# ScalarE set-up of the row-centred second-layer weights and bias: scratch outputs of the mean reductions

A Trainium2 kernel in raw Bass, reviewed for correctness before it was run.

## The reference

~~~python
import numpy as np
import jax
import jax.numpy as jnp
def _softmax(x, axis=-1):
    return jax.nn.softmax(x, axis=axis)
def _gelu(x):
    return jax.nn.gelu(x, approximate=True)
def _silu(x):
    return jax.nn.silu(x)
def _sigmoid(x):
    return jax.nn.sigmoid(x)
def _layernorm(x, axis=-1, eps=1e-05):
    m = jnp.mean(x, axis=axis, keepdims=True)
    v = jnp.var(x, axis=axis, keepdims=True)
    return (x - m) / jnp.sqrt(v + eps)
def _scatter_add(tgt, idx, src, axis=0):
    return tgt.at[idx].add(src)
def _segment_sum(src, seg, n):
    return jax.ops.segment_sum(src, seg, n)
kernel_name = 'mk_gnn_preln_d1_gnn_r32_d2c505'
def setup_inputs(seed: int=0):
    np.random.seed(seed)
    _w = jnp.asarray
    def _rec_inputs():
        import jax
        import jax.numpy as jnp
        _gk = jax.random.key(seed)
        x = -0.0003713 + 1 * jax.random.normal(jax.random.fold_in(_gk, 1), (50000, 128), jnp.float32)
        src = jax.random.randint(jax.random.fold_in(_gk, 2), (25000,), 0, 50000, jnp.int32)
        dst = jnp.minimum((50000 * jax.random.uniform(jax.random.fold_in(_gk, 3), (25000,)) ** 2.0).astype(jnp.int32), 49999)
        _o = jnp.argsort(dst, stable=True)
        src = src[_o]
        dst = dst[_o]
        edge_attr_128 = 5.93493e-05 + 1.00006 * jax.random.normal(jax.random.fold_in(_gk, 11), (25000, 128), jnp.float32)
        return (x, src, dst, edge_attr_128)
    x, src, dst, edge_attr_128 = _rec_inputs()
    def _L0_gnn_setup():
        import jax, jax.numpy as jnp
        import numpy as np
        N_NODES = 3125
        N_EDGES = 18750
        D = 128
        H = 256
        LN_EPS = 1e-05
        key = jax.random.key(seed)
        ks = jax.random.split(key, 8)
        x = jax.random.normal(ks[0], (N_NODES, D), dtype=jnp.float32)
        edge_index = jax.random.randint(ks[1], (2, N_EDGES), 0, N_NODES, dtype=jnp.int64)
        edge_attr = jax.random.normal(ks[2], (N_EDGES, D), dtype=jnp.float32)
        s1 = 1.0 / np.sqrt(H)
        s2 = 1.0 / np.sqrt(H)
        W1 = jax.random.uniform(ks[3], (H, H), jnp.float32, -s1, s1)
        b1 = jax.random.uniform(ks[4], (H,), jnp.float32, -s1, s1)
        W2 = jax.random.uniform(ks[5], (H, D), jnp.float32, -s2, s2)
        b2 = jax.random.uniform(ks[6], (D,), jnp.float32, -s2, s2)
        ln_gamma = jnp.ones((D,), jnp.float32)
        ln_beta = jnp.zeros((D,), jnp.float32)
        return {'x': x, 'edge_index': edge_index, 'edge_attr': edge_attr, 'W1': W1, 'b1': b1, 'W2': W2, 'b2': b2, 'ln_gamma': ln_gamma, 'ln_beta': ln_beta}
    _L0_gnn_all = _L0_gnn_setup()
    _L0_gnn_in = {k: v for k, v in _L0_gnn_all.items() if k in ('W1', 'b1', 'W2', 'b2', 'ln_gamma', 'ln_beta')}
    del _L0_gnn_all
    return {'x': x, 'src': src, 'dst': dst, 'edge_attr_128': edge_attr_128, 'L0_gnn_W1': _L0_gnn_in['W1'], 'L0_gnn_b1': _L0_gnn_in['b1'], 'L0_gnn_W2': _L0_gnn_in['W2'], 'L0_gnn_b2': _L0_gnn_in['b2'], 'L0_gnn_ln_gamma': _L0_gnn_in['ln_gamma'], 'L0_gnn_ln_beta': _L0_gnn_in['ln_beta']}
def reference(x, src, dst, edge_attr_128, L0_gnn_W1, L0_gnn_b1, L0_gnn_W2, L0_gnn_b2, L0_gnn_ln_gamma, L0_gnn_ln_beta):
    import jax
    import jax.numpy as jnp
    def _L0_gnn_ref(x, edge_index, edge_attr, W1, b1, W2, b2, ln_gamma, ln_beta):
        import jax, jax.numpy as jnp
        import numpy as np
        N_NODES = 3125
        N_EDGES = 18750
        D = 128
        H = 256
        LN_EPS = 1e-05
        i = edge_index[0]
        agg = jax.ops.segment_sum(edge_attr, i, num_segments=x.shape[0])
        h = jnp.concatenate([x, agg], axis=-1)
        h = jax.nn.silu(h @ W1 + b1)
        h = h @ W2 + b2
        mu = jnp.mean(h, axis=-1, keepdims=True)
        var = jnp.mean(jnp.square(h - mu), axis=-1, keepdims=True)
        h = (h - mu) * jax.lax.rsqrt(var + LN_EPS) * ln_gamma + ln_beta
        return h + x
    edge_index = jnp.stack([src, dst])
    h = jnp.maximum(_layernorm(x, axis=-1), 0.0)
    x = x + _L0_gnn_ref(h, edge_index, edge_attr_128, L0_gnn_W1, L0_gnn_b1, L0_gnn_W2, L0_gnn_b2, L0_gnn_ln_gamma, L0_gnn_ln_beta)
    return x
_drawn_inputs = setup_inputs
def setup_inputs(seed=0):
    import zlib
    import numpy as np
    out = dict(_drawn_inputs(seed))
    spreads = {'L0_gnn_ln_gamma': (1.0, 0.2), 'L0_gnn_ln_beta': (0.0, 0.1)}
    factors = {}
    for name, (base, spread) in spreads.items():
        noise = np.random.default_rng([zlib.crc32(name.encode()), seed]).standard_normal(out[name].shape)
        drawn = base * np.exp(spread * noise) if base else spread * noise
        out[name] = jnp.asarray(drawn.astype(out[name].dtype))
    for name, factor in factors.items():
        out[name] = (out[name] * factor).astype(out[name].dtype)
    return out
~~~

## The kernel before

This version failed with a data race:

~~~text
RaceCondition: Single-core race (core 0)
WRITE(junk_w) without proper synchronization with prior op WRITE(junk_w) which is Activation instruction #185, but this WRITE is only synchronized with Activation instructions through #180.
Prior Instruction I-2502 : ACT Activation out=[dt.bfloat16@junk_w_set:[[128, 128], [1, 128]], dt.float32@w2mean_set:[[2, 128], [1, 1]]] in=[dt.float32@w2f_set:[[256, 128], [1, 128]], 0, -0.0078125, 0] func=ActivationFunctionType.Copy 
Current Instruction I-2503 : ACT Activation out=[dt.bfloat16@junk_w_set:[[128, 128], [1, 128]], dt.float32@w2mean_set+1:[[2, 128], [1, 1]]] in=[dt.float32@w2f_set+128:[[256, 128], [1, 128]], 0, -0.0078125, 0] func=ActivationFunctionType.Copy 
~~~

Parts that the change does not touch are left out, as marked.

~~~python
from contextlib import ExitStack
import concourse.bass as bass
from concourse import mybir
F32 = mybir.dt.float32
F32R = mybir.dt.float32r
F16 = mybir.dt.float16
BF16 = mybir.dt.bfloat16
I32 = mybir.dt.int32
U32 = mybir.dt.uint32
ALU = mybir.AluOpType
ACT = mybir.ActivationFunctionType
P = 128
TILES = 8
HALF = TILES // 2
BLOCK = P * TILES
RING = 3
X_RING = 6
X_AHEAD = 4
EPS = 1e-5
STREAMS = 4
PAIRS = 2
CAP = P // PAIRS
BIG = 128.0
BATCH = 7
UNROLL = 4 * BATCH
LAG_TABLE = 2 * BATCH
DVE_RANKS = (2, 9, 16)
LAG_DVE_RANK = 4
RSQRT_SEED = 0x5F3759DF
CUBIC = 0.375 ** 0.5
OUTSIDE = 1 << 20
class Item:
    def __init__(self, n):
        self.n = n
    def plus(self, d):
        return type(self)(self.n + d)
    def ring(self, size):
        return self.n % size
    def number(self, factor=1, more=0):
        return factor * self.n + more
    def group(self, size, factor=1, more=0):
        return factor * (self.n // size) + more
    def exists(self, count):
        return 0 <= self.n < count
    def is_number(self, n):
        return self.n == n
class Block(Item):
    @property
    def j(self):
        return self.ring(RING)
    @property
    def xj(self):
        return self.ring(X_RING)
    def x_lap(self, factor, more=0):
        return self.group(X_RING, factor, more)
    def lap(self, factor, more=0):
        return self.group(RING, factor, more)
    def half(self, c, factor=1, more=0):
        return self.number(2 * factor, factor * c + more)
def at_least(engine, semaphore, value):
    if value > 0:
        engine.wait_ge(semaphore, value)
def gnn_layer(nc, x, src, edge_attr, W1, b1, W2, b2, gamma, beta, out):
    nodes, D = x.shape
    edges = edge_attr.shape[0]
    H = W1.shape[1]
    assert D == P and H == 2 * P and nodes % TILES == 0
    NB = -(-nodes // BLOCK)
    LAST_ROWS = (nodes - (NB - 1) * BLOCK) // TILES
    LAST_PARTS = [rows for rows in (slice(0, LAST_ROWS // 16 * 16), slice(LAST_ROWS // 16 * 16, LAST_ROWS))
                  if rows.start < rows.stop]
    NT = NB * TILES
    EC = -(-edges // P)
    FULL = edges // EC
    REST = edges - FULL * EC
    FIRST_BLOCKS = 3
    SMALLS = 11
    assert all((place + LAG_DVE_RANK) % BATCH == BATCH - 1 for place in DVE_RANKS)
    assert FULL % 16 and FULL > 16 and REST
    assert EC % UNROLL == 0 and UNROLL % STREAMS == 0 and NT <= 512
    GROUP = max(n for n in range(1, 129) if edges % n == 0)
    with ExitStack() as ctx:
        def sb(name, shape, dt):
            return ctx.enter_context(nc.sbuf_tensor(name, shape, dt))
        def psum(name, shape, dt=F32):
            return ctx.enter_context(nc.psum_tensor(name, shape, dt))
        def sem(name):
            return ctx.enter_context(nc.semaphore(name))
        spill = nc.dram_tensor("spill", (NB * BLOCK, D), F32, kind="Internal").ap()
        ident = sb("ident", [P, P], F32)
        ident16 = sb("ident16", [P, P], F16)
        swap16 = sb("swap16", [P, P], F16)
        before = sb("before", [P, P], F16)
        others = sb("others", [P, P], F16)
        zeros16 = sb("zeros16", [P, P], F16)
        iota_tile = sb("iota_tile", [P, NT], F16)
        iota_slot = sb("iota_slot", [P, UNROLL, CAP], F16)
        iota_node = sb("iota_node", [P, P], F32)
        own_node = sb("own_node", [P, NT], F32)
        own_slot = sb("own_slot", [P, 1], F32)
        neg_big = sb("neg_big", [P, 1], F32)
        neg_cap = sb("neg_cap", [P, 1], F32)
        warm = sb("warm", [P, 1], F32)
        zeros_rank = sb("zeros_rank", [P, NT], BF16)
        srci = sb("srci", [P, EC], I32)
        tmp_a = sb("tmp_a", [P, EC], I32)
        tmp_b = sb("tmp_b", [P, EC], I32)
        tmp_c = sb("tmp_c", [P, EC], I32)
        edge_no = sb("edge_no", [P, EC], I32)
        edge_low = sb("edge_low", [P, EC], I32)
        tile_of = sb("tile_of", [P, EC], F32)
        word = sb("word", [P, EC, 2], F16)
        rank = sb("rank", [P, EC], F32)
        hot_tile = sb("hot_tile", [P, UNROLL, NT], F16)
        is_slot = sb("is_slot", [P, BATCH, CAP], F16)
        hot_slot = sb("hot_slot", [P, UNROLL, 2, CAP], F16)
        junk_rank = sb("junk_rank", [P, STREAMS, NT], BF16)
        junk_rank_dve = sb("junk_rank_dve", [P, NT], BF16)
        junk_excess = sb("junk_excess", [P, PAIRS, NT], BF16)
        counts_last = sb("counts_last", [P, PAIRS, NT], F16)
        total = sb("total", [P, PAIRS, NT], F16)
        excess = sb("excess", [P, PAIRS], F32)
        words = sb("words", [P, PAIRS, NT], F16)
        w2i = sb("w2i", [P, NT], I32)
        w2hi = sb("w2hi", [P, NT], I32)
        w2lo = sb("w2lo", [P, NT], I32)
        edge16 = sb("edge16", [P, NT], F32)
        edge_f = sb("edge_f", [P, NT], F32)
        empty = sb("empty", [P, NT], F32)
        own_part = sb("own_part", [P, NT], F32)
        slot_edge = sb("slot_edge", [P, NT], U32)
        slot_node = sb("slot_node", [P, NT], F32)
        spilled = sb("spilled", [P, 1], F32)
        kept = sb("kept", [P, 1], F32)
        spilled_i = sb("spilled_i", [P, 1], I32)
        w1f = sb("w1f", [P, 2, H], F32)
        w1h = sb("w1h", [P, 2, H], F32R)
        w1l = sb("w1l", [P, 2, H], F32R)
        w2f = sb("w2f", [P, 2, D], F32)
        w2c = sb("w2c", [P, 2, D], F32)
        w2mean = sb("w2mean", [P, 2], F32)
        junk_w = sb("junk_w", [P, D], BF16)
        b1c = sb("b1c", [P, 2], F32)
        b2f = sb("b2f", [P, D], F32)
        b2c = sb("b2c", [P, D], F32)
        b2mean = sb("b2mean", [P, 1], F32)
        gammas = sb("gammas", [P, D], F32)
        betas = sb("betas", [P, D], F32)
        X = [sb(f"X{j}", [P, TILES, D], F32) for j in range(X_RING)]
        H0 = [sb(f"H0{j}", [P, TILES, D], F32) for j in range(RING)]
        R = [sb(f"R{j}", [P, TILES, D], F32) for j in range(RING)]
        G = [sb(f"G{j}", [P, TILES, D], F32) for j in range(RING)]
        HOT = [sb(f"HOT{j}", [P, TILES, P], F32) for j in range(RING)]
        hi = [sb(f"hi{c}", [P, 2, HALF * P], F32R) for c in range(2)]
        lo = [sb(f"lo{c}", [P, 2, HALF * P], F32R) for c in range(2)]
        S = [sb(f"S{c}", [P, 2, HALF * P], F32) for c in range(2)]
        T = [sb(f"T{c}", [P, HALF, D], F32) for c in range(2)]
        stats = [sb(f"stat{i}", [P, TILES, 6], F32) for i in range(2)]
        msum = sb("msum", [P, TILES], F32)
        mdif = sb("mdif", [P, TILES], F32)
        m2 = sb("m2", [P, TILES], F32)
        mdd = sb("mdd", [P, TILES], F32)
        var = sb("var", [P, 2 * TILES], F32)
        guess = [sb(f"guess{i}", [P, 2 * TILES], F32) for i in range(2)]
        guess_sq = sb("guess_sq", [P, 2 * TILES], F32)
        guess_off = sb("guess_off", [P, 2 * TILES], F32)
        rstd = [sb(f"rstd{j}", [P, 2 * TILES], F32) for j in range(RING)]
        shift = [sb(f"shift{j}", [P, TILES], F32) for j in range(RING)]
        meansq = [sb(f"meansq{j}", [P, TILES], F32) for j in range(RING)]
        junk_sq = sb("junk_sq", [P, 2, TILES, D], BF16)
        za = psum("za", [P, 2, HALF * P])
        pre = [psum(f"pre{m}", [P, 512]) for m in range(2)]
        y = [psum(f"y{i}", [P, 512]) for i in range(4)]
        table, slot_word = y[0:2], y[2:4]
        counts = [pre[0][:], pre[1][:], za[:, 0, :], za[:, 1, :]]
        src_loaded, weights_loaded = sem("src_loaded"), sem("weights_loaded")
        src_filled, slots_iota, late_const = sem("src_filled"), sem("slots_iota"), sem("late_const")
        pool_const, dve_const = sem("pool_const"), sem("dve_const")
        dve_step, words_made = sem("dve_step"), sem("words_made")
        w1h_ready, w1l_ready, means_ready, w2c_ready = sem("w1h_ready"), sem("w1l_ready"), sem("means_ready"), sem("w2c_ready")
        gather_zeroed = sem("gather_zeroed")
        tile_hot, slot_step, slot_hot = sem("tile_hot"), sem("slot_step"), sem("slot_hot")
        counted, ranked, slot_free = sem("counted"), sem("ranked"), sem("slot_free")
        ranked_dve, totals_done, excess_known = sem("ranked_dve"), sem("totals_done"), sem("excess_known")
        counts_done, counts_copied = sem("counts_done"), sem("counts_copied")
        words_copied, words_placed = [sem(f"words_copied{i}") for i in range(PAIRS)], sem("words_placed")
        spill_known, slots_ready = sem("spill_known"), sem("slots_ready")
        pool_step = sem("pool_step")
        spill_zeroed, spill_added = sem("spill_zeroed"), sem("spill_added")
        x_loaded = [sem(f"x_loaded{j}") for j in range(X_RING)]
        stored = [sem(f"stored{j}") for j in range(RING)]
        gathered = [[sem(f"gathered{j}{c}") for c in range(2)] for j in range(RING)]
        bn_done, small, powers_done = sem("bn_done"), sem("small"), sem("powers_done")
        h0_done, turn_done, hot_done, agg_done = sem("h0_done"), sem("turn_done"), sem("hot_done"), sem("agg_done")
        hi_done, lo_done = sem("hi_done"), sem("lo_done")
        pre_done, silu_done, y_done = sem("pre_done"), sem("silu_done"), sem("y_done")
        squares_done, biased = sem("squares_done"), sem("biased")
        xb_done, r_done, t_done, out_done = sem("xb_done"), sem("r_done"), sem("t_done"), sem("out_done")
        pool_passed, way_known, gathered_anew = sem("pool_passed"), sem("way_known"), sem("gathered_anew")
        def run_blocks(step):
            for n in range(NB):
                step(Block(n))
        def run_columns(step, lag):
            for n in range(EC + lag):
                step(Item(n))
        def earlier(column, places, more=0):
            before_it = sum(place < column.ring(UNROLL) for place in places)
            return column.group(UNROLL, len(places), before_it + more)
        ACT_RANKS = [place for place in range(UNROLL) if place not in DVE_RANKS]
        block = ctx.enter_context(nc.Block())
        @block.sync
        def _(sp):
            sp.wait_ge(src_filled, 1)
            for at, to in ((0, FULL // 16 * 16), (FULL // 16 * 16, FULL)):
                sp.dma_start(srci[at:to, :], src[at * EC:to * EC].rearrange("(p c) -> p c", c=EC)).then_inc(src_loaded, 16)
            sp.dma_start(srci[FULL:FULL + 1, 0:REST],
                         src[FULL * EC:edges].rearrange("(p c) -> p c", p=1)).then_inc(src_loaded, 16)
            sp.dma_start(w1f[:], W1.rearrange("(k p) h -> p k h", p=P)).then_inc(weights_loaded, 16)
            sp.dma_start(w2f[:], W2.rearrange("(k p) d -> p k d", p=P)).then_inc(weights_loaded, 16)
            sp.dma_start(b1c[:], b1.rearrange("(k p) -> p k", p=P),
                         allow_slow_non_contiguous=True).then_inc(weights_loaded, 16)
            sp.dma_start(gammas[:], gamma.partition_broadcast(P)).then_inc(weights_loaded, 16)
            sp.dma_start(betas[:], beta.partition_broadcast(P)).then_inc(weights_loaded, 16)
            sp.dma_start(b2f[:], b2.partition_broadcast(P)).then_inc(weights_loaded, 16)
            def load(b):
                at_least(sp, h0_done, b.half(0, 1, 2 - 2 * X_RING))
                at_least(sp, xb_done, b.number(1, 1 - X_RING))
                rows = LAST_ROWS if b.is_number(NB - 1) else P
                sp.dma_start(X[b.xj][0:rows], x[bass.ds(b.number(BLOCK), rows * TILES), :]
                             .rearrange("(p t) d -> p t d", t=TILES)).then_inc(x_loaded[b.xj], 16)
            def store(b):
                at_least(sp, out_done, b.half(0, 1, 2))
                rows = LAST_ROWS if b.is_number(NB - 1) else P
                sp.dma_start(out[bass.ds(b.number(BLOCK), rows * TILES), :]
                             .rearrange("(p t) d -> p t d", t=TILES), R[b.j][0:rows]).then_inc(stored[b.j], 16)
            for n in range(X_AHEAD):
                load(Block(n))
            def step(b):
                if b.plus(X_AHEAD).exists(NB):
                    load(b.plus(X_AHEAD))
                if not b.is_number(0) and not b.is_number(1):
                    store(b.plus(-2))
            run_blocks(step)
            store(Block(NB - 2))
            last = Block(NB - 1)
            to = out[(NB - 1) * BLOCK:nodes, :].rearrange("(p t) d -> p t d", t=TILES)
            for c in range(2):
                s = slice(c * HALF, (c + 1) * HALF)
                sp.wait_ge(out_done, last.half(c, 1, 1))
                for rows in LAST_PARTS:
                    sp.dma_start(to[rows, s, :], R[last.j][rows, s, :]).then_inc(stored[last.j], 16)
            for j in range(RING):
                sp.wait_ge(stored[j], 16 * (len(range(j, NB, RING)) + (j == last.j) * (2 * len(LAST_PARTS) - 1)))
        @block.gpsimd
        def _(pool):
            nc.gpsimd.memset(srci[:], OUTSIDE).then_inc(src_filled, 1)
            nc.gpsimd.memset(ident[:], 0.0).then_inc(pool_step, 1)
            nc.gpsimd.memset(before[:], 1.0).then_inc(pool_step, 1)
            pool.wait_ge(pool_step, 2)
            nc.gpsimd.affine_select(out=ident[:], in_=ident[:], compare_op=ALU.not_equal, fill=1.0, base=0,
                                    pattern=[[-1, P]], channel_multiplier=1).then_inc(pool_step, 1)
            nc.gpsimd.affine_select(out=before[:], in_=before[:], compare_op=ALU.is_gt, fill=0.0, base=0,
                                    pattern=[[1, P]], channel_multiplier=-1).then_inc(pool_step, 1)
            pool.wait_ge(pool_step, 4)
            nc.gpsimd.affine_select(out=before[:], in_=before[:], compare_op=ALU.not_equal, fill=BIG, base=0,
                                    pattern=[[-1, P]], channel_multiplier=1).then_inc(pool_step, 1)
            small_iota = dict(allow_small_or_imprecise_dtypes=True)
            nc.gpsimd.iota(edge_no[:], [[1, EC]], base=0, channel_multiplier=EC)
            done = nc.gpsimd.iota(iota_tile[:], [[1, NT]], base=0, channel_multiplier=0, **small_iota)
            done.then_inc(pool_const, 1)
            by_side = iota_slot[:].rearrange("p (a s b) r -> p a s b r", s=STREAMS // PAIRS, b=PAIRS)
            nc.gpsimd.iota(by_side[:, :, 0], [[0, UNROLL // STREAMS], [0, PAIRS], [1, CAP]],
                           base=0, channel_multiplier=0, **small_iota)
            nc.gpsimd.iota(by_side[:, :, 1], [[0, UNROLL // STREAMS], [0, PAIRS], [-1, CAP]],
                           base=CAP - 1, channel_multiplier=0, **small_iota).then_inc(slots_iota, 1)
            nc.gpsimd.tensor_copy(ident16[:], ident[:])
            nc.gpsimd.tensor_copy(swap16[:, 0:CAP], ident[:, CAP:P])
            nc.gpsimd.tensor_copy(swap16[:, CAP:P], ident[:, 0:CAP])
            nc.gpsimd.iota(iota_node[:], [[1, P]], base=0, channel_multiplier=0, **small_iota)
            nc.gpsimd.iota(own_slot[:], [[1, 1]], base=0, channel_multiplier=1, **small_iota)
            done = nc.gpsimd.iota(own_node[:], [[BLOCK, NB], [1, TILES]], base=0, channel_multiplier=TILES, **small_iota)
            done.then_inc(late_const, 1)
            pool.wait_ge(spill_known, 1)
            flag = pool.value_load(spilled_i[0:1, 0:1], min_val=0, max_val=1)
            def add_up_spill():
                pool.wait_ge(late_const, 1)
                rows_zeroed = P * TILES
                with pool.Fori(0, NB) as n:
                    pool.dma_start(spill[bass.ds(n * rows_zeroed, rows_zeroed), :]
                                   .rearrange("(p t) d -> p t d", t=TILES), G[RING - 1][:]).then_inc(spill_zeroed, 16)
                pool.wait_ge(spill_zeroed, 16 * NB)
                with pool.Fori(0, edges // GROUP) as g:
                    first = pool.snap(g * GROUP)
                    with pool.Fori(0, GROUP) as i:
                        node = pool.value_load(src[bass.ds(first + i, 1)].rearrange("(a b) -> a b", a=1),
                                               min_val=0, max_val=nodes - 1)
                        pool.dma_start(spill[bass.ds(node, 1), :], edge_attr[bass.ds(first + i, 1), :],
                                       accum_op=ALU.add).then_inc(spill_added, 16)
                        pool.wait_ge(spill_added, i * 16 + 16)
                        pool.sem_inc(pool_passed)
                    pool.dma_reset(range(spill_added.num, spill_added.num + 1))
                    pool.sem_clear(spill_added)
            def pace(b, c, k):
                if c == 0 and k == 0:
                    at_least(pool, lo_done, b.half(1, 1, 1))
                elif c == 0 and k == 1:
                    at_least(pool, t_done, b.plus(-2).half(0, 1, 1))
                elif c == 0 and k == 2:
                    at_least(pool, out_done, b.plus(-2).half(0, 1, 1))
                elif c == 0:
                    at_least(pool, lo_done, b.plus(1).half(0, 1, 1))
                elif k == 0:
                    at_least(pool, hot_done, b.number(1, 3))
                elif k == 1:
                    at_least(pool, small, b.plus(2).number(SMALLS, 7))
                elif k == 2:
                    at_least(pool, xb_done, b.number(1, 1))
                else:
                    at_least(pool, r_done, b.number(1, 1))
            def gather(b, c, source, limit, pacer=None, signal=None):
                if b.is_number(FIRST_BLOCKS) and c == 0:
                    pool.wait_ge(slots_ready, 2)
                at_least(pool, agg_done, b.half(0, 1, 2 - 2 * RING))
                for t in range(c * HALF, (c + 1) * HALF):
                    if pacer is not None:
                        pace(pacer, c, t - c * HALF)
                    nc.gpsimd.indirect_dma_start(
                        G[b.j][:, t, :], None, source,
                        bass.IndirectOffsetOnAxis(ap=slot_edge[:, bass.ds(b.number(TILES, t), 1)], axis=0),
                        bounds_check=limit, oob_is_err=False).then_inc(signal or gathered[b.j][c], 16)
            def gather_rest(source, limit):
                gather(Block(0), 1, source, limit)
                for c in range(2):
                    gather(Block(1), c, source, limit)
                def step(b):
                    if b.plus(2).exists(NB):
                        for c in range(2):
                            gather(b.plus(2), c, source, limit, pacer=b)
                run_blocks(step)
            edge_limit = pool.to_reg(edges - 1)
            pool.wait_ge(gather_zeroed, 1)
            pool.wait_ge(late_const, 1)
            pool.wait_ge(slots_ready, 1)
            gather(Block(0), 0, edge_attr, edge_limit)
            with pool.If(flag == 0):
                pool.sem_inc(way_known)
                gather_rest(edge_attr, edge_limit)
            with pool.If(flag != 0):
                spill_limit = pool.to_reg(NB * BLOCK - 1)
                add_up_spill()
                pool.wait_ge(gathered[0][0], 16 * HALF)
                gather(Block(0), 0, spill, spill_limit, signal=gathered_anew)
                pool.wait_ge(gathered_anew, 16 * HALF)
                pool.sem_inc(way_known)
                gather_rest(spill, spill_limit)
        @block.scalar
        def _(act):
            act.wait_ge(dve_const, 1)
            nc.scalar.activation(warm[:], neg_big[:], ACT.Silu)
            act.wait_ge(dve_const, 2)
            for j in range(RING):
                done = nc.scalar.copy(G[j][:], zeros16[:].unsqueeze(1).to_broadcast([P, TILES, D]))
            done.then_inc(gather_zeroed, 1)
            def rank_of(column):
                if column.ring(UNROLL) in DVE_RANKS:
                    return
                s = column.ring(STREAMS)
                act.wait_ge(counted, column.number(1, 1))
                nc.scalar.activation(junk_rank[:, s, :], counts[s][:, 0:NT], ACT.Relu, bias=neg_big[:],
                                     accum_out=rank[:, bass.ds(column.number(), 1)]).then_inc(ranked, 1)
            run_columns(rank_of, 0)
            act.wait_ge(counts_done, 1)
            nc.scalar.copy(counts_last[:], za[:, :, 0:NT]).then_inc(counts_copied, 1)
            def excess_of(s):
                act.wait_ge(totals_done, s + 1)
                nc.scalar.activation(junk_excess[:, s, :], total[:, s, :], ACT.Relu, bias=neg_cap[:],
                                     accum_out=excess[:, s:s + 1]).then_inc(excess_known, 1)
            excess_of(0)
            act.wait_ge(slot_free, EC + UNROLL)
            nc.scalar.copy(words[:, 1, :], table[1][:, 0:NT]).then_inc(words_copied[1], 1)
            excess_of(1)
            act.wait_ge(weights_loaded, 16 * 6)
            nc.scalar.copy(w1h[:], w1f[:]).then_inc(w1h_ready, 1)
            for m in range(2):
                nc.scalar.activation(junk_w[:], w2f[:, m, :], ACT.Copy, scale=-1.0 / D, accum_out=w2mean[:, m:m + 1])
            nc.scalar.activation(junk_w[:], b2f[:], ACT.Copy, scale=-1.0 / D, accum_out=b2mean[:]).then_inc(means_ready, 1)
            act.wait_ge(means_ready, 1)
            for m in range(2):
                nc.scalar.activation(w2c[:, m, :], w2f[:, m, :], ACT.Identity, bias=w2mean[:, m:m + 1])
            nc.scalar.activation(b2c[:], b2f[:], ACT.Identity, bias=b2mean[:]).then_inc(w2c_ready, 1)
            def normalise(b, c):
                act.wait_ge(powers_done, b.number(1, 1))
                at_least(act, turn_done, b.half(c, 1, 1 - 2 * RING))
                at_least(act, r_done, b.number(1, 1 - RING))
                for t in range(c * HALF, (c + 1) * HALF):
                    done = nc.scalar.activation(H0[b.j][:, t, :], X[b.xj][:, t, :], ACT.Relu,
                                                bias=shift[b.j][:, t:t + 1], scale=rstd[b.j][:, t:t + 1])
                done.then_inc(h0_done, 1)
            def split_high(b, c):
                act.wait_ge(turn_done, b.half(c, 1, 1))
                at_least(act, pre_done, b.half(c, 2, -2))
                nc.scalar.copy(hi[c][:, 0, :], za[:, 0, :])
                act.wait_ge(agg_done, b.half(c, 1, 1))
                nc.scalar.copy(hi[c][:, 1, :], za[:, 1, :]).then_inc(hi_done, 1)
            def silu(b, c):
                for m in range(2):
                    act.wait_ge(pre_done, b.half(c, 2, m + 1))
                    at_least(act, y_done, b.half(c, 1, -1))
                    nc.scalar.activation(S[c][:, m, :], pre[m][:], ACT.Silu, bias=b1c[:, m:m + 1]).then_inc(silu_done, 1)
            def bias(b, c):
                if b.is_number(0) and c == 0:
                    act.wait_ge(w2c_ready, 1)
                if b.is_number(1) and c == 0:
                    act.wait_ge(slots_ready, 2)
                at_least(act, t_done, b.half(c, 1, -3))
                nc.scalar.copy(y[2 * b.ring(2) + c][:].rearrange("p (t d) -> p t d", d=D),
                               b2c[:].unsqueeze(1).to_broadcast([P, HALF, D])).then_inc(biased, 1)
            def squares(b, c):
                p = b.ring(2)
                act.wait_ge(y_done, b.half(c, 1, 1))
                for t in range(HALF):
                    done = nc.scalar.activation(junk_sq[:, p, c * HALF + t, :], y[2 * p + c][:, t * D:(t + 1) * D], ACT.Square,
                                                scale=float(D) ** -0.5,
                                                accum_out=meansq[b.j][:, c * HALF + t:c * HALF + t + 1])
                done.then_inc(squares_done, 1)
            for c in range(2):
                normalise(Block(0), c)
            split_high(Block(0), 0)
            def step(b):
                for c in range(2):
                    ahead = b.plus(1) if c else b
                    first = b.is_number(0) and c == 0
                    if first:
                        silu(b, c)
                    if ahead.exists(NB):
                        split_high(ahead, 1 - c)
                    if not b.is_number(0):
                        squares(b.plus(-1), c)
                    if b.plus(1).exists(NB):
                        normalise(b.plus(1), c)
                    if not first:
                        silu(b, c)
                    bias(b, c)
            run_blocks(step)
            for c in range(2):
                squares(Block(NB - 1), c)
        @block.tensor
        def _(pe):
            pe.wait_ge(dve_const, 2)
            for s in range(STREAMS):
                nc.tensor.matmul(counts[s][:, 0:NT], zeros16[:], iota_tile[:], start=True, stop=True)
            for i in range(4):
                done = nc.tensor.matmul(y[i][:].rearrange("p (t d) -> p t d", d=D), zeros16[:],
                                        zeros16[:].unsqueeze(1).to_broadcast([P, HALF, D]), start=True, stop=True)
            done.then_inc(slot_free, UNROLL)
            add = dict(start=False, stop=True, skip_group_check=True)
            def column_step(column):
                early, late = column.plus(-STREAMS), column.plus(-LAG_TABLE)
                if early.exists(EC):
                    if early.ring(UNROLL) in DVE_RANKS:
                        pe.wait_ge(ranked_dve, earlier(early, DVE_RANKS, 1))
                    else:
                        pe.wait_ge(ranked, earlier(early, ACT_RANKS, 1))
                    done = nc.tensor.matmul(counts[early.ring(STREAMS)][:, 0:NT], others[:],
                                            hot_tile[:, early.ring(UNROLL), :], **add)
                    if early.is_number(EC - 1):
                        done.then_inc(counts_done, 1)
                if column.exists(EC):
                    pe.wait_ge(tile_hot, column.number(1, 1))
                    nc.tensor.matmul(counts[column.ring(STREAMS)][:, 0:NT], before[:],
                                     hot_tile[:, column.ring(UNROLL), :], **add).then_inc(counted, 1)
                if late.exists(EC):
                    pe.wait_ge(slot_hot, late.group(BATCH, 1, 1))
                    nc.tensor.matmul(table[late.ring(PAIRS)][:, 0:NT],
                                     hot_slot[:, late.ring(UNROLL)].rearrange("p w r -> p (w r)"),
                                     hot_tile[:, late.ring(UNROLL), :], **add).then_inc(slot_free, 1)
            run_columns(column_step, LAG_TABLE)
            for i in range(PAIRS):
                pe.wait_ge(words_copied[i], 1)
            pe.wait_ge(late_const, 1)
            for w in range(2):
                rows = slice(w * CAP, (w + 1) * CAP)
                for s in range(PAIRS):
                    to = ident16 if w == s else swap16
                    done = nc.tensor.matmul(slot_word[w][:, 0:NT], to[rows, :], words[rows, s, :], **add)
                done.then_inc(words_placed, 1)
            def turn_h(b, c):
                pe.wait_ge(h0_done, b.half(c, 1, 1))
                at_least(pe, hi_done, b.half(c))
                at_least(pe, lo_done, b.half(c))
                for t in range(HALF):
                    done = nc.tensor.transpose(za[:, 0, t * P:(t + 1) * P], H0[b.j][:, c * HALF + t, :], ident[:])
                done.then_inc(turn_done, 1)
            def sum_edges(b, c):
                if b.is_number(0) and c == 0:
                    pe.wait_ge(way_known, 1)
                pe.wait_ge(gathered[b.j][c], b.lap(16 * HALF, 16 * HALF))
                pe.wait_ge(hot_done, b.number(1, 1))
                for t in range(HALF):
                    done = nc.tensor.matmul(za[:, 1, t * P:(t + 1) * P], G[b.j][:, c * HALF + t, :],
                                            HOT[b.j][:, c * HALF + t, :], start=True, stop=True)
                done.then_inc(agg_done, 1)
            def layer1(b, c):
                pe.wait_ge(hi_done, b.half(c, 1, 1))
                if b.is_number(0) and c == 0:
                    pe.wait_ge(w1l_ready, 1)
                for m in range(2):
                    at_least(pe, silu_done, b.half(c, 2, m - 1))
                    cols = slice(m * P, (m + 1) * P)
                    for k in range(2):
                        nc.tensor.matmul(pre[m][:], w1h[:, k, cols], hi[c][:, k, :], start=(k == 0), stop=False)
# ... lines 512 to 549 left out
        def _(dve):
# ... lines 551 to 585 left out
            def powers(b):
                count = [0]
                def link_small(instruction):
# ... lines 589 to 600 left out
                    if b.is_number(NB + 2):
                        if place == 2:
                            scale(Block(NB - 2), 1)
                        if place == 4:
                            result(Block(NB - 2), 1)
# ... lines 606 to 637 left out
            def rank_of(column):
                at_least(dve, ranked_dve, earlier(column, DVE_RANKS))
                dve.wait_ge(counted, column.number(1, 1))
                nc.vector.scalar_tensor_tensor(
                    out=junk_rank_dve[:], in0=counts[column.ring(STREAMS)][:, 0:NT], scalar=-BIG, in1=zeros_rank[:],
                    op0=ALU.add, op1=ALU.max,
                    accum_out=rank[:, bass.ds(column.number(), 1)]).then_inc(ranked_dve, 1)
            def column_step(column):
                if column.exists(EC):
# ... lines 647 to 739 left out
            def residual(b):
                dve.wait_ge(xb_done, b.number(1, 1))
                dve.wait_ge(h0_done, b.half(1, 1, 1))
                nc.vector.tensor_tensor(out=R[b.j][:], in0=H0[b.j][:], in1=R[b.j][:], op=ALU.add).then_inc(r_done, 1)
            def scale(b, c):
                dve.wait_ge(powers_done, b.number(1, 1 + RING))
                for t in range(HALF):
# ... lines 747 to 768 left out
            def step(b):
# ... lines 770 to 772 left out
                elif not b.is_number(1):
                    for c in range(2):
                        scale(b.plus(-2), c)
                    for c in range(2):
                        result(b.plus(-2), c)
# ... lines 778 to 780 left out
            run_blocks(step)
            scale(Block(NB - 2), 0)
            result(Block(NB - 2), 0)
            powers(Block(NB + 2))
            for c in range(2):
                scale(Block(NB - 1), c)
                result(Block(NB - 1), c)
_INS = ['x', 'src', 'edge_attr_128', 'L0_gnn_W1', 'L0_gnn_b1', 'L0_gnn_W2', 'L0_gnn_b2', 'L0_gnn_ln_gamma',
        'L0_gnn_ln_beta']
def kernel(**inputs):
# ... lines 791 to 796 left out
    for name in _INS:
        a = _np.ascontiguousarray(inputs[name])
        arrays[f"in_{name}_dram"] = a
        args.append(nc.dram_tensor(f"in_{name}_dram", a.shape, _mybir.dt.from_np(a.dtype), kind="ExternalInput").ap())
    shape = _np.asarray(inputs['x']).shape
    args.append(nc.dram_tensor("out_dram", shape, _mybir.dt.float32, kind="ExternalOutput").ap())
# ... lines 803 to 806 left out
~~~

## The change

The second linear layer is centred ahead of time. ScalarE sums each row of W2, and b2, with a scale of -1/D through `accum_out`, then adds the negative means back, so that the layer's output has zero mean and its LayerNorm needs only a mean of squares. The elementwise results of the three reductions are discarded. The scratch tensor `junk_w` now has three slices, one per reduction, so the three instructions can follow each other with no waits between them.

~~~diff
--- before.py
+++ after.py
@@ -138,9 +138,9 @@
         w1l = sb("w1l", [P, 2, H], F32R)
         w2f = sb("w2f", [P, 2, D], F32)
         w2c = sb("w2c", [P, 2, D], F32)
         w2mean = sb("w2mean", [P, 2], F32)
-        junk_w = sb("junk_w", [P, D], BF16)
+        junk_w = sb("junk_w", [P, 3, D], BF16)
         b1c = sb("b1c", [P, 2], F32)
         b2f = sb("b2f", [P, D], F32)
         b2c = sb("b2c", [P, D], F32)
         b2mean = sb("b2mean", [P, 1], F32)
@@ -381,10 +381,10 @@
             excess_of(1)
             act.wait_ge(weights_loaded, 16 * 6)
             nc.scalar.copy(w1h[:], w1f[:]).then_inc(w1h_ready, 1)
             for m in range(2):
-                nc.scalar.activation(junk_w[:], w2f[:, m, :], ACT.Copy, scale=-1.0 / D, accum_out=w2mean[:, m:m + 1])
-            nc.scalar.activation(junk_w[:], b2f[:], ACT.Copy, scale=-1.0 / D, accum_out=b2mean[:]).then_inc(means_ready, 1)
+                nc.scalar.activation(junk_w[:, m, :], w2f[:, m, :], ACT.Copy, scale=-1.0 / D, accum_out=w2mean[:, m:m + 1])
+            nc.scalar.activation(junk_w[:, 2, :], b2f[:], ACT.Copy, scale=-1.0 / D, accum_out=b2mean[:]).then_inc(means_ready, 1)
             act.wait_ge(means_ready, 1)
             for m in range(2):
                 nc.scalar.activation(w2c[:, m, :], w2f[:, m, :], ACT.Identity, bias=w2mean[:, m:m + 1])
             nc.scalar.activation(b2c[:], b2f[:], ACT.Identity, bias=b2mean[:]).then_inc(w2c_ready, 1)
~~~

## The check

The check is the build for the chip, then a run in the instruction-level simulator with its race detector on. The run must end, and the outputs must be finite and agree with the reference within bounds. The ways it can end:

A. it passes
B. a data race: two accesses to the same memory (SBUF, PSUM or DRAM) that nothing orders, a PSUM bank conflict among them
C. a semaphore race: a wait that different increments can meet, or an increment or clear that is not ordered with a wait and can change what the wait sees
D. deadlock or hang: instructions wait on each other for ever, whether the build finds the cycle, the simulator stops, or the run times out
E. NaN or inf turns up in an output or on the way
F. wrong values: finite, but they differ from the reference by more than the check allows
G. a read of memory that was never written or still holds another tile's data, or an access out of bounds
H. the build refuses the kernel: no space, an operand or instruction that the hardware rules do not allow, or a check of the builder such as low-precision accumulation
I. the chip stops the program with an error

## The review, before the run

**The reported race.** Two back-to-back ScalarE instructions wrote all of `junk_w`, and the second was ordered only through Activation #180. Now the outputs are `junk_w[:, 0, :]`, `junk_w[:, 1, :]` and `junk_w[:, 2, :]`. These are disjoint 256-byte ranges per partition. Each is written once in the whole run, since this code sits outside every loop. No visible line reads `junk_w`.

**The other outputs of these instructions.** The accumulators go to `w2mean[:, 0:1]`, `w2mean[:, 1:2]` and `b2mean`, which do not overlap. The detector must judge neighbouring columns exactly. `rank_of` already writes adjacent columns of `rank` from unordered ScalarE instructions, and the old run got past all of those.

**Means to consumers.** Only the third reduction carries `.then_inc(means_ready, 1)`, and ScalarE then does `act.wait_ge(means_ready, 1)`. ScalarE is in order, and the detector speaks of being synchronized "through #180". A wait on the last reduction therefore covers the first two. `means_ready` has one visible increment and one visible wait, so nothing else visible can satisfy it.

**Inputs.** `w2f` and `b2f` come by DMA. `act.wait_ge(weights_loaded, 16 * 6)` equals the full total of the six loads, so no partial count can pass.

**w2c and b2c to users.** `bias` waits `w2c_ready` at block 0 before reading `b2c`. The second-layer matmul lies in the omitted lines. It must follow `biased` to accumulate on the seeded bank, and that orders it after `w2c` as well.

**Space.** With NT=392 and EC=196, the listed SBUF tensors sum to about 189,200 bytes per partition including the extra 512. That is below the roughly 208 KiB the Trainium skill's SBUF page gives as usable. PSUM is unchanged: `za` 2 banks, `pre` 2, `y` 4, which makes 8.

**Shapes and dtypes.** `junk_w[:, m, :]` is [128, 128], like `w2f[:, m, :]` and `b2f[:]`. BF16 scratch with an F32 accumulator is the form that already built.

**Code the old run never reached.** The old run stopped at ScalarE #186, before the first `normalise`, so the block loop is the real risk.
- `junk_sq` has two block slots. `squares(b)` waits `y_done` of its own half. That follows `silu(b, c)`, which ScalarE issues after `squares(b-1, c)`. Reuse from b-2 is ordered.
- `meansq` has ring 3. `squares(b+3)` comes after `normalise(b+4)`, which waits `powers_done >= b+5`. That is past `powers(b+3)`, its reader.
- `y` banks: `bias` waits `t_done >= 2n+c-3`, exactly the scale of (n-2, c). `scale` waits for powers, which should follow `squares_done` in omitted lines, so ScalarE and VectorE should not share a bank.
- `y[0:2]` also held `table`. PE waits both `words_copied` before the first layer, and `silu(0,0)` precedes `bias(0,0)`. `y[2:4]` is guarded by `slots_ready >= 2`.
- The written bits of `y` are set across 512 columns by the opening zero matmuls with `start=True`. ScalarE's seed leaves them set, as the skill's PSUM page states, so the later accumulation adds to it.
- `hi[c]` waits `pre_done >= 4n+2c-2`; `S[c]` waits `y_done >= 2n+c-1`; `H0` waits `turn_done >= 2n+c-5` and `r_done >= n-2`. All match their rings.
- X loads wait `h0_done >= 2n-10` and `xb_done >= n-5`, which matches six slots.
- Progress: the order in `pace` places `r_done(b)` at the end of VectorE's step b. `bias(b, 0)` waiting on `scale(b-2, 0)` then closes no cycle.

**Numerics.** The scale -1/128 yields the negative row mean, and Identity with that bias centres the row. Squares scaled by D^-0.5 sum to the variance. This matches the reference.

**Least trust.** The omitted second-layer and VectorE lines in the block loop, which the previous run never exercised in this form, deserve the least trust.

Chances: A 79%, B 9%, C 2%, D 3%, E 1%, F 3%, G 1%, H 1%, I 1%.

Forecast: A

## The result

The version passed the check. It also gave the right result on a Trainium2 chip.

## Why

**The place that was changed.** The earlier try failed on two ScalarE instructions that both wrote the whole of `junk_w`, the second ordered only "through #180". Counting the ScalarE code up to that point gives:
- #1: the `warm` activation.
- #2 to #4: three copies into `G`.
- #5 to #179: 175 rank instructions. EC is 196, and 25 of every 28 places are not in `DVE_RANKS`.
- #180: the `counts_last` copy.
- #181: the first `excess_of`.
- #182: the `words` copy.
- #183: the second `excess_of`.
- #184: the `w1h` copy.
- #185: the first reduction over `w2f`.

The last entry agrees with the tool's number for the prior write. No wait separates #185 from #186, so program order on one engine did not count as ordering.

The new outputs are `junk_w[:, m, :]` for m = 0 and 1, and `junk_w[:, 2, :]`. They are three separate ranges of 128 BF16 elements, each written once, and no line printed above reads them. With no shared bytes there is nothing left to order. A tensor of two slices, with the `b2f` reduction back in slice 0, would have put #185 and #187 on the same bytes with no wait between them, so the same report would be expected (not run).

**The accumulators.** `w2mean[:, m:m + 1]` and `b2mean[:]` are distinct columns or tensors. The pass shows that the detector accepts unordered writes to neighbouring columns.

**The read of the means.** The Identity activations take `bias=w2mean[:, m:m + 1]` and `bias=b2mean[:]`. Only the third reduction increments `means_ready`, and `act.wait_ge(means_ready, 1)` follows it. The pass shows that this one wait covers the two reductions before it. Deleting it would leave the accumulators read by the same engine with no wait. The Trainium skill's VectorE page reports a stale read for a ScalarE accumulator output used as the next operation's `scale`. That deletion was not run.

**Inputs.** Six DMAs add 16 each to `weights_loaded`, and ScalarE waits for `16 * 6`, the whole total. A wait for 16 * 5 could have been met while one load was still incomplete.

**Scratch that is reused in the loops.** `junk_rank` has four slices, used again every four columns. PE waits for the rank of `column.plus(-STREAMS)` before the matmul that increments `counted` for the new column, and ScalarE waits on `counted`. That trip through PE orders the reuse. `junk_sq` has two block slots. The `y_done` wait in `squares` follows a `silu` that ScalarE issues after the earlier block's squares, so the older writes are covered.

**Rings in the block loop.** For block n and half c:
- `bias` waits for `t_done` at 2n + c - 3, the count after half (n-2, c), the previous user of that `y` bank.
- `normalise` waits for `turn_done` at 2n + c - 5 and for `r_done` at n - 2, which are the last uses of that `H0` slot by block n-3.
- `split_high` waits for `pre_done` at 4n + 2c - 2, after both layer-1 groups of half (n-1, c).

A value one lower in any of these would drop the last prior use from the wait (not run).

**What is not settled.** The second-layer matmuls and much of the VectorE program are left out. Their ordering and their accumulation onto the `b2c` seed rest on the pass and not on a line. Nothing shown says whether the branch `flag != 0` was executed. With 25,000 edges over 392 tiles, a tile averages about 64 edges, or about 32 for the `CAP` = 64 slots of each of its two pairs, so `flag == 0` is the likely way.

## On a chip

The Trainium skill's PSUM page says written-bits persist on the core from one kernel to the next; the opening matmuls with `start=True` in the code clear and set those of the `y` banks. The result reports a right answer on a Trainium2 chip for this version, but nothing shown covers the `flag != 0` branch there.

## The review in hindsight

The forecast was right. The step that decided it was "These are disjoint 256-byte ranges per partition. Each is written once in the whole run", joined with the check that `means_ready` on the last reduction covers the first two. The review then went past the repaired lines into the block loop, which the reported race comes before in ScalarE order, and worked the ring waits out with numbers.

One step was weaker than it reads. "The order in `pace` places `r_done(b)` at the end of VectorE's step b" is inferred from the Pool engine's waits, because the lines of VectorE's `step` that would show it are left out. The conclusion that no cycle closes there is settled by the run and not by that argument.

The review also gave #186 without saying where it came from. The report numbers only the prior write, #185; its operands, `w2mean_set` and then `w2mean_set+1`, tie the two instructions to the two trips of the `w2f` loop, and the count above confirms it.

## What to carry to other kernels

Scratch outputs that nobody reads still count as writes, and two ScalarE instructions that write the same bytes with no wait between them were reported here as a race. When a repair gives each instruction its own slice, count the slices against the instructions that can be in flight, and check that any reuse in a loop passes through a semaphore wait or an explicit drain. Keep the wait between an accumulator output and the instruction that takes it as an operand, because issue order on one engine does not make that read safe.
